# A change to a kernel

A Trainium2 kernel in raw Bass. Each change is traced through the code before it is run; then its result is given, and at the end why.

## The inputs

From the reference program:

~~~python
kernel_name = 'mk_adaln_ffn_d2_seqx_r8_590d56'
~~~

The reference program's inputs, by name, type and shape:

~~~text
x: float32 [16, 128, 256]
cond_2048: float32 [16, 256]
L0_cond_Wq: float32 [128, 128]
L0_cond_Wo: float32 [128, 128]
L0_ffn_lut: float32 [16]
L0_ffn_gate_idx: int32 [688, 256]
L0_ffn_up_idx: int32 [688, 256]
L0_ffn_down_idx: int32 [256, 688]
L1_cond_W_emb: float32 [256, 512]
L1_cond_b_emb: float32 [512]
L1_cond_g_norm: float32 [256]
L1_cond_W_qkv: float32 [256, 768]
L1_cond_g_q: float32 [16]
L1_cond_g_k: float32 [16]
L1_cond_W_out: float32 [256, 256]
L1_ffn_Wr: float32 [256, 4]
L1_ffn_br: float32 [4]
L1_ffn_Wg: float32 [4, 256, 1024]
L1_ffn_Wu: float32 [4, 256, 1024]
L1_ffn_Wd: float32 [4, 1024, 256]
~~~

## The kernel

This version passes the check below. Parts that the changes do not touch are left out, as marked.

~~~python
from contextlib import ExitStack
import numpy as np
import concourse.bass as bass
from concourse import mybir
F32 = mybir.dt.float32
BF16 = mybir.dt.bfloat16
I32 = mybir.dt.int32
ALU = mybir.AluOpType
ACT = mybir.ActivationFunctionType
AX = mybir.AxisListType
P = 128
B, D, T = 16, 128, 256
KT = T // P
# ... lines 14 to 16 left out
INTER = 688
MT = -(-INTER // P)
MLAST = INTER - (MT - 1) * P
LUT = 16
H1, DK1 = 16, 16
EPS = 1e-6
E, FF = 4, 1024
FT = FF // P
TOK = B * D
CH = 512
TPC = CH // P
SLOTS = TOK // P + E - 1
ROW = 2 * T + 1
# ... lines 30 to 40 left out
C_ID, C_TRI, C_EV, C_SEL = 0, P, 2 * P, 2 * P + 1
# ... lines 42 to 46 left out
NEWTON = 3
# ... lines 48 to 68 left out
def program(nc, x, cond, condT, consts, wqT, woT, lut, idx_all, w_emb, b_emb, g_norm, w_qkv, g_q, g_k,
            w_out, w_outT, w_r, b_r, w_all, out, tok_x, tok_r, idx_low):
    with ExitStack() as ctx:
        def sb(name, shape, dt=F32):
            return ctx.enter_context(nc.sbuf_tensor(name, shape, dt))
        def sem(name):
            return ctx.enter_context(nc.semaphore(name))
        PA, PB, PC, PD = (ctx.enter_context(nc.psum_tensor(n, [P, 1024], F32)) for n in ("PA", "PB", "PC", "PD"))
        cst = sb("cst", [P, C_N])
        ident = cst[:, C_ID:C_ID + P]
# ... lines 79 to 81 left out
        rows = sb("rows", [P, B, ROW])
# ... lines 83 to 101 left out
        xall = f32(B, T).rearrange("p (b t) -> p b t", b=B)
# ... lines 103 to 117 left out
        h_hi = bf(MT, CH).rearrange("p (m t) -> p m t", m=MT)
        h_lo = bf(MT, CH).rearrange("p (m t) -> p m t", m=MT)
# ... lines 120 to 123 left out
        def w0d(w, m):
            n = P if m < MT - 1 else MLAST
            o = 2 * GCOLS + m * T
            return w[0:n, o:o + T]
# ... lines 128 to 165 left out
        hf = wst[:, 1, :].rearrange("p (n t) -> p n t", n=2)
# ... lines 167 to 170 left out
        gcol = sb("gcol", [P, KT, B])
        scol = sb("scol", [P, KT, B])
        wqkv = sb("wqkv", [P, KT, 3 * T])
        gqk = sb("gqk", [P, 2, DK1])
        gg = sb("gg", [P, DK1])
        gb = sb("gb", [P, 1])
        w2 = sb("w2", [P, KT, T + E])
        w2T = sb("w2T", [P, KT, T])
        wr = sb("wr", [P, KT, E])
        br = sb("br", [P, E])
        sqx = sb("sqx", [P, T])
# ... lines 182 to 187 stand in the diff
        ms = sb("ms", [P, 2 * H1])
        rs = sb("rs", [P, 2 * H1])
        qk_raw = part([P, 2, H1, DK1])
        qk = part([P, 2, H1, DK1])
        q4 = part([P, H1, 4, DK1], BF16)
        k4 = part([P, H1, 4, DK1], BF16)
        qT = part([P, 1024], BF16)
        kT = part([P, 1024], BF16)
        v1 = vu[:].rearrange("p a k h d -> p a (k h) d")
        rden1 = sb("rden1", [P, H1])
        cq1 = part([P, H1 * HS])
# ... lines 199 to 231 left out
        S = {}
# ... lines 233 to 235 left out
        new("warm", "x", "x_mid", "x_rest", "mk0", "mk1", "present", "minus_row", "wo1", "cst", "ck", "wq", "lut", "small3", "wqkv", "idx", "idxc", "idxs", "hot0", "hot1", "hot_first0", "hot_first1", "pad", "keep", "kept", "wkept", "ones", "init", "sel", "kprep",
# ... lines 237 to 239 left out
            "g", "sil", "u", "hf", "hh", "hl", "dn", "x1",
            "w2a", "w2r", "w2", "emb", "gcol", "gg", "gb", "gmx",
            "ssq", "rstd", "nwx", "xr", "xt3", "xnT", "qkv", "sq", "raw", "mean", "ms", "nw", "qkn", "qg", "h4", "l4",
            "qT", "qTe", "kTe", "s3", "e3", "v1", "c3", "cq1", "rd3", "on", "oT", "t3", "te3", "lg",
            "wst00", "wst10", "wst20", "wst01", "wst11", "wst21", "wsh0", "wsh1", "wsl0", "wsl1", "wsl2",
            "rv", "r", "rx", "rp", "te", "slot", "rows", "asel", "bsel", "inv", "tokn",
            "xld0", "xld1", "res0", "res1", "tT", "th", "tl", "gu", "gs", "uu", "hm", "hT", "hTh", "hTl", "y", "yo", "so0", "so1")
        def unless_first(engine, semaphore, count):
            if not (isinstance(count, int) and count <= 0):
                engine.wait_ge(semaphore, count)
        def hot_rows(c):
            return idx_low[:, bass.ds(c * LHOT, LHOT)].unsqueeze(1).broadcast_to([LG, LUT, LHOT])
        block = ctx.enter_context(nc.Block())
        LAST = B - 1
        U = B // 2
        @block.sync
        def _(sp):
            def load_x(b, par):
                sp.dma_start(xs[:, par, :], x[bass.ds(b, 1)].rearrange("b d t -> d (b t)")).then_inc(S[f"xs{par}"], 16)
            def load_mask(b, par):
                if not (isinstance(b, int) and b < 2):
                    sp.wait_ge(S["present"], b - 1)
                sp.dma_start(mk[:, par, :], cond[bass.ds(b, 1), :].broadcast_to([P, T])).then_inc(S[f"mk{par}"], 16)
            sp.dma_start(xall[:, 0:2], x[0:2].rearrange("b d t -> d b t")).then_inc(S["x"], 16)
# ... lines 264 to 268 left out
            sp.dma_start(xall[:, 2:4], x[2:4].rearrange("b d t -> d b t")).then_inc(S["x_mid"], 16)
# ... lines 270 to 272 left out
            sp.dma_start(xall[:, 4:B], x[4:B].rearrange("b d t -> d b t")).then_inc(S["x_rest"], 16)
# ... lines 274 to 285 left out
            sp.wait_ge(S["x1"], B)
            sp.wait_ge(S["pad"], 32)
            sp.dma_start(tok_r[0:TOK, 0:T].rearrange("(b p) t -> p b t", p=P), rows[:, :, T:2 * T]).then_inc(S["keep"], 16)
# ... lines 289 to 309 left out
            sp.wait_ge(S["rows"], 1)
            sp.dma_start(tok_r[0:TOK, T:REST].rearrange("(b p) t -> p b t", p=P), rows[:, :, 2 * T:ROW], allow_slow_non_contiguous=True).then_inc(S["wkept"], 16)
        @block.gpsimd
        def _(pool):
# ... lines 314 to 364 left out
            pool.dma_start(wqkv[:], w_qkv.rearrange("(k p) n -> p k n", p=P)).then_inc(S["wqkv"], 16)
# ... lines 366 to 370 left out
            pool.dma_start(tok_x[TOK:TOK + 1, :], pad[:, 0:T]).then_inc(S["pad"], 16)
            pool.dma_start(tok_r[TOK:TOK + 1, :], pad).then_inc(S["pad"], 16)
            pool.wait_ge(S["x1"], B)
# ... lines 374 to 383 left out
            def gather_in(j):
                if j >= 2:
                    pool.wait_ge(S["tT"], j - 1)
                pool.indirect_dma_start(xin[:, j % 2, :], None, tok_x,
                                        bass.IndirectOffsetOnAxis(ap=tokn[:, j:j + 1], axis=0)).then_inc(S[f"xld{j % 2}"], 16)
            def gather_rest(j):
                if j >= 2:
                    pool.wait_ge(S["yo"], j - 1)
                pool.indirect_dma_start(xres[:, j % 2, :], None, tok_r,
                                        bass.IndirectOffsetOnAxis(ap=tokn[:, j:j + 1], axis=0)).then_inc(S[f"res{j % 2}"], 16)
# ... lines 394 to 417 left out
        def _(act):
# ... lines 419 to 425 left out
            def high(b):
                act.wait_ge(S["pp"], b + 1)
                unless_first(act, S["pq"], 2 * b)
                nc.scalar.copy(ph[:], PA[:, 0:T]).then_inc(S["ph"], 1)
            def stacks(b, par, h):
# ... lines 431 to 435 left out
                nc.scalar.copy(qs[:, par, o].rearrange("p (n t) -> p n t", n=2), both[:, :, 0, :]).then_inc(S["k3"], 1)
# ... lines 437 to 444 left out
            def exps(b, c, s):
                unless_first(act, S["ctx"], b)
                act.wait_ge(S["st"], 8 * b + 2 * c + (1 - s) + 1)
                o = slice(s * 512, (s + 1) * 512)
                nc.scalar.activation(probs[:, c, o], PC[:, o], ACT.Exp, scale=SCALE0).then_inc(S["ex"], 1)
            def context_out(b):
                act.wait_ge(S["wo"], b + 1)
                unless_first(act, S["cl"], b)
                nc.scalar.copy(c_out, PD[:, T:2 * T]).then_inc(S["c"], 1)
            def looked_up(c):
                act.wait_ge(S["lmm"], c + 1)
                nc.scalar.copy(w0t[:, :, bass.ds(c * LCOLS, LCOLS)], PD[:, 512:1024].rearrange("p (h c) -> p h c", h=2)
# ... lines 457 to 465 left out
            def body(i, par, before=True, after=True):
                if before:
# ... lines 468 to 478 left out
                if before:
# ... lines 480 to 482 left out
                if before:
# ... lines 484 to 487 left out
            body(1, 1, before=False)
            body(2, 0)
            with act.Fori(1, U - 1) as u:
# ... lines 491 to 503 left out
                    context_out(LAST - 1)
            for c in range(LAST, LCH):
                looked_up(c)
            context_out(LAST)
            def sum_squares(b):
                act.wait_ge(S["x1"], b + 1)
                unless_first(act, S["ssq"], b)
# ... lines 511 to 521 stand in the diff
                    if m >= 2:
                        act.wait_ge(S["hf"], MT * c + m - 1)
                    else:
                        unless_first(act, S["hf"], MT * c)
                    nc.scalar.activation(sil[0:n, m % 2, :], g, ACT.Silu).then_inc(S["sil"], 1)
# ... lines 527 to 560 stand in the diff
                unless_first(act, S["qT"], 2 * b)
                unless_first(act, S["l4"], 2 * b)
                nc.scalar.copy(q4[:, :, 0:2, :], qk[:, 0].unsqueeze(2).broadcast_to([P, H1, 2, DK1])).then_inc(S["h4"], 1)
                act.wait_ge(S["qkn"], 2 * b + 2)
                nc.scalar.copy(k4[:, :, 0::2, :], qk[:, 1].unsqueeze(2).broadcast_to([P, H1, 2, DK1])).then_inc(S["h4"], 1)
            def exps1(b, par, c):
                act.wait_ge(S["s3"], 2 * b + c + 1)
                if not (isinstance(b, int) and b < 2):
                    act.wait_ge(S["c3"], b - 1)
                nc.scalar.activation(probs[:, 2 * par + c, :], PA[:], ACT.Exp, scale=DK1 ** -0.5, bias=gb[:]
                                     ).then_inc(S["e3"], 1)
            def qT_out(b):
                act.wait_ge(S["qT"], 2 * b + 1)
                unless_first(act, S["s3"], 2 * b)
                nc.scalar.copy(qT, PC[:, 0:512].bitcast(BF16)).then_inc(S["qTe"], 1)
            def result(b):
# ... lines 577 to 585 stand in the diff
                if after:
                    squares(i + 1)
                qT_out(i)
                if after >= 2:
                    scaled(i + 2)
                exps1(i, par, 0)
                if after:
                    values1(i + 1, 1 - par)
                if after >= 2:
                    modulated(i + 2)
# ... lines 596 to 610 stand in the diff
            body1(LAST - 1, 0, after=1)
            body1(LAST, 1, after=0)
            result(LAST - 1)
            result(LAST)
            act.wait_ge(S["rx"], 1)
            nc.scalar.activation(ex[:], ex[:], ACT.Exp).then_inc(S["rx"], 1)
            def x_high(j, par):
                act.wait_ge(S["tT"], j + 1)
                nc.scalar.copy(xT_hi[:, par, :], PD[:, 0:T]).then_inc(S["th"], 1)
# ... lines 620 to 623 left out
            def h_high(j):
                act.wait_ge(S["hT"], j + 1)
                unless_first(act, S["y"], j)
                nc.scalar.copy(hT_hi, PC[:]).then_inc(S["hTh"], 1)
# ... lines 628 to 637 left out
            with act.Fori(1, (SLOTS - 2) // 2) as u:
# ... lines 639 to 644 left out
        def _(pe):
            mm = nc.tensor.matmul
# ... lines 647 to 651 left out
            def project(b, par):
                pe.wait_ge(S["xm"], b + 1)
                unless_first(pe, S["k3"], 4 * b)
                mm(PA[:, 0:T], wq1[:], xm[:, par, :], start=True, stop=True).then_inc(S["pp"], 1)
            def place(b, par, h):
# ... lines 657 to 662 left out
                def part(k, n, low):
                    r = slice((2 * h + n) * HS, (2 * h + n + 1) * HS)
                    return mm(PA[:, n * 512 + k * T:n * 512 + (k + 1) * T], sel[r, k, low].rearrange("p s d g -> p (s d g)"),
# ... lines 666 to 670 left out
                for n in range(2):
                    r = slice((2 * h + n) * HS, (2 * h + n) * HS + 1)
                    ins = mm(PA[:, n * 512 + T:n * 512 + 2 * T], minus_row[r, :], present[r, par, :],
# ... lines 674 to 713 left out
            def look_up(c, par, parts=range(4)):
                if 0 in parts:
                    pe.wait_ge(S["onehot"], c + 1)
                    pe.wait_ge(S["q2"], min(c + 2, B) if isinstance(c, int) else c + 2)
                    if isinstance(c, int) and c >= LAST:
                        pe.wait_ge(S["w0"], c)
                bank = PD[:, 512:1024].rearrange("p (h c) -> p h c", h=2)
# ... lines 721 to 733 left out
            def outputs0(b):
                pe.wait_ge(S["ct"], b + 1)
                pe.wait_ge(S["vu"], min(b + 2, B) if isinstance(b, int) else b + 2)
                for qt in range(KT):
                    ins = mm(PD[:, T + qt * P:T + (qt + 1) * P], cT[:, qt * P:(qt + 1) * P], wo1[:], start=True, stop=True)
                ins.then_inc(S["wo"], 1)
# ... lines 740 to 751 left out
            def body(i, par, half, before=True, after=True):
# ... lines 753 to 763 left out
                if before:
                    look_up(i - 2, par, range(0, 1))
                pair(1, 1)
                if before:
# ... lines 768 to 771 left out
                if before:
                    outputs0(i - 2)
                pair(2, 1)
                if before:
# ... lines 776 to 783 left out
            body(1, 1, 0, before=False)
# ... lines 785 to 787 left out
            with pe.Fori(1, U - 1) as u:
# ... lines 789 to 791 left out
            for c in range(4):
# ... lines 793 to 797 left out
                if c == 1:
                    outputs0(LAST - 1)
# ... lines 800 to 804 left out
            def norm_and_router():
                pe.wait_ge(S["small3"], 16 * 9)
                pe.wait_ge(S["ck"], 16)
                pe.wait_ge(S["ex"], 8 * B)
                for m in range(4):
                    for kt in range(KT):
                        ins = mm(PC[:, m * B:(m + 1) * B], wemb[:, kt, m * P:(m + 1) * P], ck[:, kt, :],
                                 start=(kt == 0), stop=(kt == KT - 1))
                ins.then_inc(S["emb"], 1)
                pe.wait_ge(S["w2a"], 2 * KT)
                for m in range(KT):
                    for kt in range(KT):
                        ins = mm(PC[:, 512 + m * E:512 + (m + 1) * E], w2T[:, kt, m * P:(m + 1) * P], wr[:, kt, :],
# ... lines 818 to 827 stand in the diff
                        o = bank[:, (m % 2) * 512:(m % 2 + 1) * 512]
                        k = 0
                        for kt in range(KT):
                            for w, v in ((w0_hi, c_hi), (w0_hi, c_lo), (w0_lo, c_hi)):
                                ins = mm(o, w0(w, which, kt, m), v[:, kt, tok], start=(k == 0), stop=(k == 3 * KT - 1))
                                k += 1
                        ins.then_inc(S[done], 1)
# ... lines 835 to 882 stand in the diff
                    unless_first(pe, S[done], b)
                    bank = PC[:, n * 512:(n + 1) * 512].bitcast(BF16)
                    for pr in range(H1 // 2):
                        ins = pe.transpose(bank[:, pr * P:(pr + 1) * P],
                                           src[:, 2 * pr:2 * pr + 2].rearrange("p h s d -> p (h s d)"), identb[:])
                    ins.then_inc(S["qT"], 1)
            def scores1(b, c):
                pe.wait_ge(S["qTe"], b + 1)
                pe.wait_ge(S["kTe"], b + 1)
                unless_first(pe, S["e3"], 2 * b + c)
                for s in range(2):
                    r = slice(64 * s, 64 * s + 64)
                    for n in range(4):
                        pr = 4 * c + n
                        ins = mm(PA[:, s * 512 + n * P:s * 512 + (n + 1) * P], kT[r, pr * P:(pr + 1) * P],
                                 qT[r, pr * P:(pr + 1) * P], start=True, stop=True)
                ins.then_inc(S["s3"], 1)
            def contexts1(b, par):
                pe.wait_ge(S["v1"], b + 1)
                unless_first(pe, S["cq1"], b)
                pe.wait_ge(S["e3"], 2 * b + 2)
                for c in range(2):
                    for s in range(2):
                        for n in range(GROUP):
                            o = s * 512 + n * P
                            ins = mm(PD[n * HS:(n + 1) * HS, (2 * s + c) * P:(2 * s + c + 1) * P],
                                     v1[:, par, 8 * c + 2 * n + s, :], probs[:, 2 * par + c, o:o + P], start=True, stop=True)
                ins.then_inc(S["c3"], 1)
            def outputs(b):
# ... lines 912 to 914 left out
                for kt in range(KT):
                    ins = mm(PD[:, 512:512 + T + E], oT[:, kt, :], w2[:, kt, :], start=(kt == 0), stop=(kt == KT - 1))
                ins.then_inc(S["t3"], 1)
            def body1(i, par, before=True, after=2):
                if after >= 1:
                    queries_keys(i + 1)
                turn(i)
                if before:
                    contexts1(i - 1, 1 - par)
                scores1(i, 0)
                if after >= 1:
                    values1(i + 1)
                if after >= 2:
                    turn_x(i + 2)
# ... lines 929 to 938 stand in the diff
                body1(2 * u, 0)
                body1(2 * u + 1, 1)
            body1(LAST - 1, 0, after=1)
            body1(LAST, 1, after=0)
            contexts1(LAST, 1)
            outputs(LAST)
            pe.wait_ge(S["r"], 1)
            flat = oh[:].rearrange("p b e -> p (b e)")
            mm(PA[:, 0:B * E], cst[:, C_TRI:C_TRI + P], flat, start=True, stop=True)
            mm(PB[:, 0:B * E], ones[:], flat, start=True, stop=True).then_inc(S["rp"], 1)
            pe.wait_ge(S["bsel"], 2)
            for b in range(B):
                if b % (B // 2) == 0:
                    pe.wait_ge(S["asel"], 2 * b // B + 1)
                ins = mm(PC[:, 0:2 * SLOTS], asel[:, b, :], bsel[:, b].rearrange("p a j -> p (a j)"), start=(b == 0), stop=(b == B - 1))
# ... lines 954 to 957 left out
            def tile_in(j, half, par):
                pe.wait_ge(S[f"xld{par}"], 16 * (half + 1))
                unless_first(pe, S["tl"], j)
                for kt in range(KT):
                    ins = pe.transpose(PD[:, kt * P:(kt + 1) * P], xin[:, par, kt * P:(kt + 1) * P], ident)
                ins.then_inc(S["tT"], 1)
            def gate_up(j, par, e, bank, w_hi, w_lo, free, done):
                pe.wait_ge(S["tl"], j + 1)
                unless_first(pe, S[free], j)
                for n in range(2):
                    k = 0
                    for kt in range(KT):
                        o = bass.ds(e * (KT * FF) + (kt * FF + n * 512), 512)
                        xo = slice(kt * P, (kt + 1) * P)
                        for v, w in ((xT_hi, w_hi), (xT_hi, w_lo), (xT_lo, w_hi)):
                            ins = mm(bank[:, n * 512:(n + 1) * 512], v[:, par, xo], w[:, o], start=(k == 0), stop=(k == 3 * KT - 1))
                            k += 1
                ins.then_inc(S[done], 1)
            def turn_h(j):
                pe.wait_ge(S["hm"], j + 1)
                unless_first(pe, S["hTl"], j)
                for f in range(FT):
                    ins = pe.transpose(PC[:, f * P:(f + 1) * P], hh[:, f * P:(f + 1) * P], ident)
                ins.then_inc(S["hT"], 1)
            def down(j, e):
                pe.wait_ge(S["hTh"], j + 1)
                pe.wait_ge(S["hTl"], j + 1)
                unless_first(pe, S["yo"], j)
                k = 0
                for f in range(FT):
                    o = bass.ds(e * (FT * T) + f * T, T)
                    for v, w in ((hT_hi, wd_hi), (hT_hi, wd_lo), (hT_lo, wd_hi)):
                        ins = mm(PD[:, 512:512 + T], v[:, f * P:(f + 1) * P], w[:, o], start=(k == 0), stop=(k == 3 * FT - 1))
                        k += 1
                ins.then_inc(S["y"], 1)
            def expert_of(j):
                return pe.value_load(te[0:1, bass.ds(j, 1)], min_val=0, max_val=E - 1)
            def tile(j, half, par, more=True):
                gate_up(j, par, expert_of(j), PA, wg_hi, wg_lo, "gs", "gu")
                turn_h(j - 1)
                gate_up(j, par, expert_of(j), PB, wu_hi, wu_lo, "hm", "uu")
                if more:
                    tile_in(j + 1, half + par, 1 - par)
                down(j - 1, expert_of(j - 1))
# ... lines 1002 to 1015 left out
        def _(dve):
# ... lines 1017 to 1030 left out
            v.tensor_copy(identb[:], ident).then_inc(S["init"], 1)
# ... lines 1032 to 1059 left out
            def max_columns(b):
                cols = mcol.rearrange("p q r (s m) -> p r s q m", s=2)
                unless_first(dve, S["mt"], b)
                v.tensor_copy(mcol[:, :, :, ROW_ABSENT::64].rearrange("p q r s -> p q (r s)"),
                              nbig[:, :, bass.ds(b, 1)].broadcast_to([P, KT, 2 * PAIRS])).then_inc(S["mc"], 1)
# ... lines 1065 to 1069 left out
            def add_max(b, par):
                dve.wait_ge(S["mt"], b + 1)
                v.tensor_tensor(qs[:, par, :], PD[:, 512:1024].bitcast(BF16), qs[:, par, :], ALU.add).then_inc(S["q2"], 1)
            def normalise(b, step):
                if step == 0:
                    dve.wait_ge(S["ctx"], b + 1)
                    v.transpose(cq, PD[:, 0:2 * T]).then_inc(S["cq"], 1)
# ... lines 1077 to 1089 left out
            def body(i, par, half, before=True, after=True):
                if before:
                    normalise(i - 2, 0)
                maximum(i, 0, 0)
                if before:
# ... lines 1095 to 1097 left out
                if before:
# ... lines 1099 to 1117 left out
            body(1, 1, 0, before=False)
            body(2, 0, 0)
            with dve.Fori(1, U - 1) as u:
# ... lines 1121 to 1130 left out
            for kt in range(KT):
                v.tensor_tensor(w2[:, kt, kt * P:(kt + 1) * P], w2[:, kt, kt * P:(kt + 1) * P], ident, ALU.add
                                ).then_inc(S["w2a"], 1)
                v.tensor_tensor(w2T[:, kt, kt * P:(kt + 1) * P], w2T[:, kt, kt * P:(kt + 1) * P], ident, ALU.add
# ... lines 1135 to 1139 left out
            v.tensor_scalar(gb[:], gb[:], -(DK1 ** 0.5), None, ALU.mult).then_inc(S["gb"], 1)
            dve.wait_ge(S["emb"], 1)
            for kt in range(KT):
                v.tensor_scalar(gcol[:, kt, :], PC[:, kt * B:(kt + 1) * B], bemb[:, kt:kt + 1], 1.0, ALU.add, ALU.add
                                ).then_inc(S["gcol"], 1)
                v.tensor_scalar(scol[:, kt, :], PC[:, (KT + kt) * B:(KT + kt + 1) * B], bemb[:, KT + kt:KT + kt + 1], None,
                                ALU.add).then_inc(S["gcol"], 1)
            dve.wait_ge(S["gcol"], 4)
            for kt in range(KT):
                v.tensor_scalar(gcol[:, kt, :], gcol[:, kt, :], gnorm[:, kt:kt + 1], None, ALU.mult).then_inc(S["gcol"], 1)
# ... lines 1150 to 1160 stand in the diff
                    unless_first(dve, S["hl"], k if m == 0 else k - 1)
                    v.tensor_tensor(hf[0:n, m % 2, :], PB[0:n, (m % 2) * 512:(m % 2 + 1) * 512], sil[0:n, m % 2, :],
# ... lines 1163 to 1177 stand in the diff
                return v.tensor_scalar(y.bitcast(I32), y.bitcast(I32), -1.0, float(RSQRT), ALU.mult, ALU.add)
            def square(t, y):
                return v.scalar_tensor_tensor(out=t, in0=y, scalar=-0.5, in1=y, op0=ALU.mult, op1=ALU.mult)
            def times(t, x):
# ... lines 1182 to 1201 stand in the diff
                v.tensor_copy(kT, PC[:, 512:1024].bitcast(BF16)).then_inc(S["kTe"], 1)
            STEPS = 2 + 3 * NEWTON
            def mean_squares(b):
                dve.wait_ge(S["sq"], b + 1)
                v.tensor_reduce(ms[:], sq.rearrange("p (h d) -> p h d", d=DK1), AX.X, ALU.add).then_inc(S["mean"], 1)
                dve.wait_ge(S["mean"], b + 1)
                v.tensor_scalar(ms[:], ms[:], EPS, None, ALU.add).then_inc(S["ms"], 1)
            def factors(b, k):
                if k == 0:
                    dve.wait_ge(S["ms"], b + 1)
                else:
                    dve.wait_ge(S["nw"], STEPS * b + k)
                if k == 0:
                    step = guess(rs[:], ms[:])
                elif k == 1:
                    step = guess_end(rs[:])
                elif k % 3 == 2:
                    step = square(newt[:], rs[:])
                elif k % 3 == 0:
                    step = times(newt[:], ms[:])
                else:
                    step = better(rs[:], newt[:])
                step.then_inc(S["nw"], 1)
            def scaled_qk(b):
                dve.wait_ge(S["raw"], b + 1)
                dve.wait_ge(S["nw"], STEPS * b + STEPS)
                unless_first(dve, S["h4"], 2 * b)
                unless_first(dve, S["l4"], 2 * b)
                for n in range(2):
                    v.tensor_tensor(qk[:, n], qk_raw[:, n],
                                    rs[:, n * H1:(n + 1) * H1].unsqueeze(2).broadcast_to([P, H1, DK1]), ALU.mult
                                    ).then_inc(S["qkn"], 1)
                dve.wait_ge(S["qkn"], 2 * b + 1)
                v.tensor_tensor(qk[:, 0], qk[:, 0], gg[:].unsqueeze(1).broadcast_to([P, H1, DK1]), ALU.mult
                                ).then_inc(S["qg"], 1)
            def low_parts(b):
                dve.wait_ge(S["h4"], 2 * b + 1)
                v.tensor_tensor(q4[:, :, 2:4, :], qk[:, 0].unsqueeze(2).broadcast_to([P, H1, 2, DK1]), q4[:, :, 0:2, :],
                                ALU.subtract).then_inc(S["l4"], 1)
                dve.wait_ge(S["h4"], 2 * b + 2)
                v.tensor_tensor(k4[:, :, 1::2, :], qk[:, 1].unsqueeze(2).broadcast_to([P, H1, 2, DK1]), k4[:, :, 0::2, :],
                                ALU.subtract).then_inc(S["l4"], 1)
            def contexts_by_token(b):
                dve.wait_ge(S["c3"], b + 1)
                v.transpose(cq1, PD[:, 0:H1 * HS]).then_inc(S["cq1"], 1)
            def denominators(b):
                dve.wait_ge(S["cq1"], b + 1)
                v.reciprocal(rden1[:], cq1.rearrange("p (n d) -> p n d", d=HS)[:, :, DK1]).then_inc(S["rd3"], 1)
            def quotients(b):
                dve.wait_ge(S["rd3"], b + 1)
                v.tensor_tensor(cn1.rearrange("p (n s d) -> p s n d", s=2, d=DK1),
                                cq1.rearrange("p (s n d) -> p s n d", s=2, d=HS)[:, :, :, 0:DK1],
                                rden1[:].rearrange("p (s n) -> p s n", s=2).unsqueeze(3).broadcast_to([P, 2, H1 // 2, DK1]),
# ... lines 1255 to 1259 left out
            def logits(b):
                dve.wait_ge(S["te3"], b + 1)
                v.tensor_tensor(lg[:, bass.ds(b, 1), :], PD[:, 512 + T:512 + T + E].unsqueeze(1), br[:].unsqueeze(1), ALU.add
                                ).then_inc(S["lg"], 1)
            def weight_low(u, n, par, half):
# ... lines 1265 to 1267 left out
                o = bass.ds(u * PIECE + n * SUB, SUB)
                v.tensor_tensor(all_lo[:, o], wst[:, n, par * SUB:(par + 1) * SUB], all_hi[:, o], ALU.subtract
                                ).then_inc(S[f"wsl{n}"], 1)
            def body1(i, par, half, results=True, before=True, after=True):
                if after:
                    mean_squares(i + 1)
                kT_out(i)
                weight_low(i, 0, par, half)
                if after:
                    factors(i + 1, 0)
                if results:
                    logits(i - 2)
                if after:
                    factors(i + 1, 1)
                if before:
                    contexts_by_token(i - 1)
                if after:
                    factors(i + 1, 2)
                if before:
                    denominators(i - 1)
                if after:
                    factors(i + 1, 3)
                if after:
                    factors(i + 1, 4)
                if before:
                    quotients(i - 1)
                if after:
                    factors(i + 1, 5)
                    factors(i + 1, 6)
                if before:
                    quotients_by_column(i - 1)
                if after:
                    factors(i + 1, 7)
                    factors(i + 1, 8)
                    factors(i + 1, 9)
                    factors(i + 1, 10)
                    scaled_qk(i + 1)
                weight_low(i, 1, par, half)
# ... lines 1306 to 1317 stand in the diff
                body1(2 * u + 1, 1, u)
            body1(LAST - 1, 0, U - 1)
            body1(LAST, 1, U - 1, after=False)
            logits(LAST - 1)
            contexts_by_token(LAST)
            denominators(LAST)
            quotients(LAST)
            quotients_by_column(LAST)
# ... lines 1326 to 1332 left out
            wide = lmx[:].unsqueeze(2).broadcast_to([P, B, E])
# ... lines 1334 to 1344 left out
            done(v.tensor_reduce(es[:], ex[:], AX.X, ALU.add))
            v.reciprocal(rows[:, :, 2 * T], es[:]).then_inc(S["rows"], 1)
            dve.wait_ge(S["rp"], 1)
            done(v.tensor_copy(tot[:], PB[:, 0:B * E].rearrange("p (b e) -> p e b", e=E)))
            for e in range(E):
                done(v.tensor_tensor_scan(run[:, e, :], ones[:, 0:B], tot[:, e, :], 0.0, ALU.mult, ALU.add))
            done(v.tensor_scalar(cnt[:], run[:, :, B - 1], float(P - 1), None, ALU.add))
# ... lines 1352 to 1354 left out
            for e in range(1, E):
                done(v.tensor_tensor(first[:, e:e + 1], first[:, e - 1:e], ntile[:, e - 1:e], ALU.add))
            done(v.tensor_tensor(place[:], run[:].rearrange("p e b -> p b e"), tot[:].rearrange("p e b -> p b e"), ALU.subtract))
            done(v.tensor_tensor(place[:], PA[:, 0:B * E].rearrange("p (b e) -> p b e", e=E), place[:], ALU.add))
            done(v.scalar_tensor_tensor(out=place[:], in0=first[:].unsqueeze(1).broadcast_to([P, B, E]), scalar=float(P),
                                        in1=place[:], op0=ALU.mult, op1=ALU.add))
            done(v.tensor_tensor(place[:], place[:], oh[:], ALU.mult))
            done(v.tensor_reduce(slotf[:], place[:], AX.X, ALU.add))
# ... lines 1363 to 1365 left out
            done(v.tensor_tensor(eq, cst[:, C_ROWS:C_ROWS + SLOTS].unsqueeze(1).broadcast_to([P, B, SLOTS]),
                                 tile_of[:].unsqueeze(2).broadcast_to([P, B, SLOTS]), ALU.is_equal))
            v.tensor_tensor(bsel[:, :, 0, :], eq, cst[:, C_BV:C_BV + B].unsqueeze(2).broadcast_to([P, B, SLOTS]), ALU.mult
                            ).then_inc(S["bsel"], 1)
            v.tensor_scalar(bsel[:, :, 1, :], eq, cst[:, C_T:C_T + 1], None, ALU.mult).then_inc(S["bsel"], 1)
            for h in range(2):
                o = slice(h * B // 2, (h + 1) * B // 2)
                v.tensor_tensor(asel[:, o], cst[:, C_R:C_R + P].unsqueeze(1).broadcast_to([P, B // 2, P]),
                                within[:, o].unsqueeze(2).broadcast_to([P, B // 2, P]), ALU.is_equal).then_inc(S["asel"], 1)
            tiles = cst[:, C_ROWS:C_ROWS + SLOTS]
            done(v.tensor_scalar(tef[:], tiles, first[:, 1:2], None, ALU.is_ge))
            for e in range(2, E):
                done(v.scalar_tensor_tensor(out=tef[:], in0=tiles, scalar=first[:, e:e + 1], in1=tef[:], op0=ALU.is_ge,
                                            op1=ALU.add))
            v.tensor_copy(te[:], tef[:]).then_inc(S["te"], 1)
            dve.wait_ge(S["inv"], 1)
            done(v.tensor_copy(eq[:, 0, :], PC[:, 0:SLOTS]))
            v.scalar_tensor_tensor(out=tokn[:], in0=PC[:, SLOTS:2 * SLOTS], scalar=float(TOK), in1=eq[:, 0, :], op0=ALU.add,
                                   op1=ALU.add).then_inc(S["tokn"], 1)
            def x_low(j, par):
                dve.wait_ge(S["th"], j + 1)
                v.tensor_tensor(xT_lo[:, par, :], PD[:, 0:T], xT_hi[:, par, :], ALU.subtract).then_inc(S["tl"], 1)
            def hidden(j):
# ... lines 1389 to 1391 left out
                v.tensor_tensor(hh, PB[:], gs, ALU.mult).then_inc(S["hm"], 1)
            def h_low(j):
                dve.wait_ge(S["hTh"], j + 1)
                unless_first(dve, S["y"], j)
                v.tensor_tensor(hT_lo, PC[:], hT_hi, ALU.subtract).then_inc(S["hTl"], 1)
            def result(j, par, half, back):
# ... lines 1398 to 1401 left out
                v.scalar_tensor_tensor(out=yo[:, par, :], in0=PD[:, 512:512 + T], scalar=xres[:, par, T:T + 1],
                                       in1=xres[:, par, 0:T], op0=ALU.mult, op1=ALU.add).then_inc(S["yo"], 1)
# ... lines 1404 to 1421 left out
def kernel(x, cond_2048, L0_cond_Wq, L0_cond_Wo, L0_ffn_lut, L0_ffn_gate_idx, L0_ffn_up_idx, L0_ffn_down_idx,
# ... lines 1423 to 1429 left out
    down = np.asarray(L0_ffn_down_idx).T
    down = np.concatenate([down, np.zeros((MT * P - INTER, T), down.dtype)])
# ... lines 1432 to 1457 left out
~~~

## The check

Each version is built for the chip and then run in the instruction-level simulator with its race detector on. The run must end, and the outputs must be finite and agree with the reference within bounds. A version can fail by a data race, a semaphore race, a deadlock, NaN or inf, wrong values, a read of memory that it has not written, or a refusal by the build. The simulator fills memory that was never written with NaN and refuses most reads of bytes that still belong to an earlier tile.

## Change 1, to the kernel above

~~~diff
--- before.py
+++ after.py
@@ -182,6 +182,7 @@
         ssq = sb("ssq", [P, B])
         rstd = sb("rstd", [P, B])
         newt = sb("newt", [P, 2 * H1])
+        newx = sb("newx", [P, B])
         xr = part([P, T])
         xnT = part([P, KT, P])
         sq = part([P, 2 * T])
@@ -511,11 +512,8 @@
                 fixed()
                 nc.scalar.activation(sqx[:].unsqueeze(1), rows[:, bass.ds(b, 1), T:2 * T], ACT.Square,
                                      scale=T ** -0.5, accum_out=ssq[:, bass.ds(b, 1)]).then_inc(S["ssq"], 1)
-            def gate_chunk(c, before=True):
+            def gate_chunk(c, between):
                 for m in range(MT):
-                    if m == MT // 2 and before:
-                        for t in range(TPC):
-                            sum_squares(TPC * (c - 1) + t)
                     n = P if m < MT - 1 else MLAST
                     g = PA[0:n, (m % 2) * 512:(m % 2 + 1) * 512]
                     act.wait_ge(S["g"], MT * c + m + 1)
@@ -527,34 +525,30 @@
                     act.wait_ge(S["hf"], MT * c + m + 1)
                     unless_first(act, S["dn"], MT * c)
                     nc.scalar.copy(h_hi[0:n, m, :], hf[0:n, m % 2, :]).then_inc(S["hh"], 1)
-            gate_chunk(0, before=False)
-            with act.Fori(1, TOK // CH) as c:
-                gate_chunk(c)
-            for t in range(TPC):
-                sum_squares(B - TPC + t)
+                    between(m)
             def scaled(b):
                 unless_first(act, S["xt3"], b)
                 fixed()
                 nc.scalar.activation(xr.unsqueeze(1), rows[:, bass.ds(b, 1), T:2 * T], ACT.Copy, scale=rstd[:, bass.ds(b, 1)]
                                      ).then_inc(S["xr"], 1)
-            def modulated(b):
+            def modulated(b, bank=PB):
                 act.wait_ge(S["xt3"], b + 1)
                 unless_first(act, S["qkv"], 2 * b)
                 fixed()
                 for kt in range(KT):
-                    nc.scalar.activation(xnT[:, kt, :], PB[:, 512 + kt * P:512 + (kt + 1) * P], ACT.Identity,
+                    nc.scalar.activation(xnT[:, kt, :], bank[:, 512 + kt * P:512 + (kt + 1) * P], ACT.Identity,
                                          scale=gcol[:, kt, bass.ds(b, 1)], bias=scol[:, kt, bass.ds(b, 1)]).then_inc(S["xnT"], 1)
-            def squares(b):
+            def squares(b, bank=PB):
                 act.wait_ge(S["qkv"], 2 * b + 1)
                 unless_first(act, S["mean"], b)
-                nc.scalar.activation(sq, PB[:, 0:512], ACT.Square, scale=DK1 ** -0.5).then_inc(S["sq"], 1)
+                nc.scalar.activation(sq, bank[:, 0:512], ACT.Square, scale=DK1 ** -0.5).then_inc(S["sq"], 1)
                 unless_first(act, S["qkn"], 2 * b)
-                nc.scalar.copy(qk_raw.rearrange("p a h d -> p (a h d)"), PB[:, 0:512]).then_inc(S["raw"], 1)
-            def values1(b, par):
+                nc.scalar.copy(qk_raw.rearrange("p a h d -> p (a h d)"), bank[:, 0:512]).then_inc(S["raw"], 1)
+            def values1(b, par, bank=PB):
                 act.wait_ge(S["qkv"], 2 * b + 2)
                 if not (isinstance(b, int) and b < 2):
                     act.wait_ge(S["c3"], b - 1)
-                nc.scalar.copy(v1[:, par, :, 0:DK1], PB[:, 512:512 + T].rearrange("p (h d) -> p h d", h=H1)
+                nc.scalar.copy(v1[:, par, :, 0:DK1], bank[:, 512:512 + T].rearrange("p (h d) -> p h d", h=H1)
                                ).then_inc(S["v1"], 1)
             def high_parts(b):
                 act.wait_ge(S["qg"], b + 1)
@@ -577,9 +571,31 @@
                 act.wait_ge(S["t3"], b + 1)
                 fixed()
                 nc.scalar.copy(rows[:, bass.ds(b, 1), 0:T], PD[:, 512:512 + T].unsqueeze(1)).then_inc(S["te3"], 1)
+            def totals(c):
+                for t in range(TPC):
+                    sum_squares(TPC * c + t)
+            def earlier(c):
+                return lambda m: totals(c - 1) if m == MT // 2 - 1 else None
+            def meanwhile3(m):
+                if m == 0:
+                    act.wait_ge(S["gcol"], 6)
+                    act.wait_ge(S["rstd"], 2 + 3 * NEWTON)
+                    scaled(0)
+                if m == 1:
+                    modulated(0, PD)
+                if m == 2:
+                    squares(0, PD)
+                    scaled(1)
+                if m == 3:
+                    values1(0, 0, PD)
+                    totals(2)
+                if m == 4:
+                    modulated(1, PD)
+            gate_chunk(0, lambda m: None)
+            gate_chunk(1, earlier(1))
+            gate_chunk(2, earlier(2))
+            gate_chunk(3, meanwhile3)
             act.wait_ge(S["gb"], 1)
-            act.wait_ge(S["gcol"], 6)
-            act.wait_ge(S["rstd"], 2 + 3 * NEWTON)
             def body1(i, par, before=True, after=2):
                 if before:
                     result(i - 2)
@@ -596,15 +612,11 @@
                 exps1(i, par, 1)
                 if after:
                     high_parts(i + 1)
-            scaled(0)
-            modulated(0)
-            scaled(1)
-            squares(0)
-            values1(0, 0)
-            modulated(1)
             high_parts(0)
             body1(0, 0, before=False)
+            totals(3)
             body1(1, 1, before=False)
+            act.wait_ge(S["rstd"], 2 * (2 + 3 * NEWTON))
             with act.Fori(1, U - 1) as u:
                 body1(2 * u, 0)
                 body1(2 * u + 1, 1)
@@ -818,10 +830,10 @@
                                  start=(kt == 0), stop=(kt == KT - 1))
                 ins.then_inc(S["w2r"], 1)
             pe.wait_ge(S["w0"], LCH)
-            def chunk(c):
+            def chunk(c, between):
                 pe.wait_ge(S["ch"], TPC * c + TPC)
                 pe.wait_ge(S["cl"], TPC * c + TPC)
-                tok = bass.ds(c * CH, CH)
+                tok = slice(c * CH, (c + 1) * CH)
                 def up(m):
                     for which, bank, done in ((0, PA, "g"), (1, PB, "u")):
                         unless_first(pe, S["hf"], MT * c + max(m - 1, 0))
@@ -835,48 +847,62 @@
                 def down(m):
                     n = P if m < MT - 1 else MLAST
                     pe.wait_ge(S["hl"], MT * c + m + 1)
-                    if m == 0 and isinstance(c, int):
-                        pe.wait_ge(S["c"], B)
+                    if m == 0 and c == 0:
                         pe.wait_ge(S["gcol"], 4)
                         pe.wait_ge(S["w2"], 1)
                     elif m == 0:
                         pe.wait_ge(S["x1"], TPC * c)
                     for t in range(TPC):
-                        o = (PC, PD)[t // 2][:, (t % 2) * 512:(t % 2) * 512 + T]
+                        o = PC[:, t * T:(t + 1) * T]
                         for k, (v, w) in enumerate(((h_hi, w0_hi), (h_hi, w0_lo), (h_lo, w0_hi))):
                             ins = mm(o, v[0:n, m, t * P:(t + 1) * P], w0d(w, m), start=(m == 0 and k == 0),
                                      stop=(m == MT - 1 and k == 2))
                     ins.then_inc(S["dn"], 1)
-                up(0)
-                if isinstance(c, int):
-                    outputs0(LAST)
-                    norm_and_router()
-                for m in range(1, MT):
+                for m in range(MT):
                     up(m)
-                    down(m - 1)
+                    if m > 0:
+                        down(m - 1)
+                    between(m)
                 down(MT - 1)
-            chunk(0)
-            with pe.Fori(1, TOK // CH) as c:
-                chunk(c)
             pe.wait_ge(S["w2"], 1)
             pe.wait_ge(S["wqkv"], 16)
-            def turn_x(b):
+            def turn_x(b, bank=PB):
                 pe.wait_ge(S["xr"], b + 1)
                 unless_first(pe, S["v1"], b)
                 for kt in range(KT):
-                    ins = pe.transpose(PB[:, 512 + kt * P:512 + (kt + 1) * P], xr[:, kt * P:(kt + 1) * P], ident)
+                    ins = pe.transpose(bank[:, 512 + kt * P:512 + (kt + 1) * P], xr[:, kt * P:(kt + 1) * P], ident)
                 ins.then_inc(S["xt3"], 1)
-            def queries_keys(b):
+            def queries_keys(b, bank=PB):
                 pe.wait_ge(S["xnT"], 2 * b + 2)
                 unless_first(pe, S["raw"], b)
                 for kt in range(KT):
-                    ins = mm(PB[:, 0:512], xnT[:, kt, :], wqkv[:, kt, 0:512], start=(kt == 0), stop=(kt == KT - 1))
+                    ins = mm(bank[:, 0:512], xnT[:, kt, :], wqkv[:, kt, 0:512], start=(kt == 0), stop=(kt == KT - 1))
                 ins.then_inc(S["qkv"], 1)
-            def values1(b):
+            def values1(b, bank=PB):
                 pe.wait_ge(S["xnT"], 2 * b + 2)
                 for kt in range(KT):
-                    ins = mm(PB[:, 512:512 + T], xnT[:, kt, :], wqkv[:, kt, 512:768], start=(kt == 0), stop=(kt == KT - 1))
+                    ins = mm(bank[:, 512:512 + T], xnT[:, kt, :], wqkv[:, kt, 512:768], start=(kt == 0), stop=(kt == KT - 1))
                 ins.then_inc(S["qkv"], 1)
+            def meanwhile0(m):
+                if m == 0:
+                    outputs0(LAST)
+                    norm_and_router()
+            def meanwhile3(m):
+                if m == 0:
+                    pe.wait_ge(S["c"], B)
+                    pe.wait_ge(S["w2"], 1)
+                    pe.wait_ge(S["wqkv"], 16)
+                    turn_x(0, PD)
+                if m == 1:
+                    queries_keys(0, PD)
+                if m == 2:
+                    values1(0, PD)
+                if m == 3:
+                    turn_x(1, PD)
+            chunk(0, meanwhile0)
+            chunk(1, lambda m: None)
+            chunk(2, lambda m: None)
+            chunk(3, meanwhile3)
             def turn(b):
                 for n, (src, done) in enumerate(((q4, "qTe"), (k4, "kTe"))):
                     pe.wait_ge(S["l4"], 2 * b + n + 1)
@@ -929,10 +955,8 @@
                 scores1(i, 1)
                 if before:
                     outputs(i - 1)
-            turn_x(0)
-            queries_keys(0)
-            values1(0)
-            turn_x(1)
+            pe.wait_ge(S["hf"], MT * (TOK // CH))
+            pe.wait_ge(S["x1"], B)
             body1(0, 0, before=False)
             body1(1, 1)
             with pe.Fori(1, U - 1) as u:
@@ -1150,11 +1174,11 @@
             dve.wait_ge(S["w2r"], 1)
             v.tensor_copy(w2[:, :, T:T + E], PC[:, 512:512 + KT * E].rearrange("p (k e) -> p k e", k=KT)).then_inc(S["w2"], 1)
             dve.wait_ge(S["gcol"], 6)
-            def hidden_chunk(c):
+            def hidden_chunk(c, between):
                 for m in range(MT):
                     n = P if m < MT - 1 else MLAST
                     k = MT * c + m
-                    if isinstance(c, int) and m == 1:
+                    if k == 1:
                         dve.wait_ge(S["cl"], B)
                     dve.wait_ge(S["sil"], k + 1)
                     dve.wait_ge(S["u"], k + 1)
@@ -1163,15 +1187,12 @@
                                     ALU.mult).then_inc(S["hf"], 1)
                     dve.wait_ge(S["hh"], k + 1)
                     v.tensor_tensor(h_lo[0:n, m, :], hf[0:n, m % 2, :], h_hi[0:n, m, :], ALU.subtract).then_inc(S["hl"], 1)
+                    between(m)
                 dve.wait_ge(S["dn"], MT * c + MT)
-                for t in range(TPC):
-                    b = TPC * c + t
-                    v.tensor_tensor(rows[:, bass.ds(b, 1), T:2 * T],
-                                    (PC, PD)[t // 2][:, (t % 2) * 512:(t % 2) * 512 + T].unsqueeze(1),
-                                    xall[:, bass.ds(b, 1), :], ALU.add).then_inc(S["x1"], 1)
-            hidden_chunk(0)
-            with dve.Fori(1, TOK // CH) as c:
-                hidden_chunk(c)
+                for t in range(0, TPC, 2):
+                    o = slice(TPC * c + t, TPC * c + t + 2)
+                    v.tensor_tensor(rows[:, o, T:2 * T], PC[:, t * T:(t + 2) * T].rearrange("p (b t) -> p b t", b=2),
+                                    xall[:, o, :], ALU.add).then_inc(S["x1"], 2)
             def guess(y, x):
                 return v.tensor_scalar(y.bitcast(I32), x.bitcast(I32), 1, None, ALU.arith_shift_right)
             def guess_end(y):
@@ -1182,20 +1203,26 @@
                 return v.tensor_tensor(t, t, x, ALU.mult)
             def better(y, t):
                 return v.scalar_tensor_tensor(out=y, in0=t, scalar=1.5, in1=y, op0=ALU.add, op1=ALU.mult)
-            dve.wait_ge(S["ssq"], B)
-            v.tensor_scalar(ssq[:], ssq[:], EPS, None, ALU.add).then_inc(S["nwx"], 1)
-            dve.wait_ge(S["nwx"], 1)
-            guess(rstd[:], ssq[:]).then_inc(S["rstd"], 1)
-            dve.wait_ge(S["rstd"], 1)
-            guess_end(rstd[:]).then_inc(S["rstd"], 1)
-            for n in range(NEWTON):
-                dve.wait_ge(S["rstd"], 3 * n + 2)
-                square(newt[:, 0:B], rstd[:]).then_inc(S["rstd"], 1)
-                dve.wait_ge(S["rstd"], 3 * n + 3)
-                times(newt[:, 0:B], ssq[:]).then_inc(S["rstd"], 1)
-                dve.wait_ge(S["rstd"], 3 * n + 4)
-                better(rstd[:], newt[:, 0:B]).then_inc(S["rstd"], 1)
-            dve.wait_ge(S["rstd"], 2 + 3 * NEWTON)
+            HALVES = 2 + 3 * NEWTON
+            def row_scales(h, steps):
+                o = slice(h * B // 2, (h + 1) * B // 2)
+                for k in steps:
+                    if k == 0:
+                        dve.wait_ge(S["ssq"], (h + 1) * B // 2)
+                        v.tensor_scalar(ssq[:, o], ssq[:, o], EPS, None, ALU.add).then_inc(S["nwx"], 1)
+                        dve.wait_ge(S["nwx"], h + 1)
+                        guess(rstd[:, o], ssq[:, o]).then_inc(S["rstd"], 1)
+                        continue
+                    dve.wait_ge(S["rstd"], h * HALVES + k)
+                    if k == 1:
+                        step = guess_end(rstd[:, o])
+                    elif k % 3 == 2:
+                        step = square(newx[:, o], rstd[:, o])
+                    elif k % 3 == 0:
+                        step = times(newx[:, o], ssq[:, o])
+                    else:
+                        step = better(rstd[:, o], newx[:, o])
+                    step.then_inc(S["rstd"], 1)
             def kT_out(b):
                 dve.wait_ge(S["qT"], 2 * b + 2)
                 unless_first(dve, S["s3"], 2 * b)
@@ -1306,12 +1333,27 @@
                 if after:
                     low_parts(i + 1)
                 weight_low(i, 2, par, half)
-            mean_squares(0)
-            for k in range(STEPS):
-                factors(0, k)
-            scaled_qk(0)
+            def meanwhile2(m):
+                if m == 4:
+                    row_scales(0, range(6))
+                if m == 5:
+                    row_scales(0, range(6, HALVES))
+            def meanwhile3(m):
+                if m == 3:
+                    mean_squares(0)
+                    for k in range(4):
+                        factors(0, k)
+                if m == 4:
+                    for k in range(4, STEPS):
+                        factors(0, k)
+                    scaled_qk(0)
+            hidden_chunk(0, lambda m: None)
+            hidden_chunk(1, lambda m: None)
+            hidden_chunk(2, meanwhile2)
+            hidden_chunk(3, meanwhile3)
             low_parts(0)
             body1(0, 0, 0, results=False, before=False)
+            row_scales(1, range(HALVES))
             body1(1, 1, 0, results=False)
             with dve.Fori(1, U - 1) as u:
                 body1(2 * u, 0, u)
~~~

### Trace

1. The diff, in order.
 - `newx` [P,16] fp32 is added to SBUF.
 - Act: `gate_chunk(c, between)` runs a callback after each `hh`. The Fori becomes four static chunks. `scaled`, `modulated`, `squares` and `values1` for rows 0 and 1 move into chunk 3 and read PD. `totals(3)` sits after `body1(0)`, and a wait `rstd >= 22` is added.
 - PE: `chunk(c, between)` is static. `down` now accumulates into `PC[:, t*T:(t+1)*T]` instead of one bank of PC or PD per t. Row 0 and 1 turns and projections move to PD in chunk 3. The waits `hf >= 24` and `x1 >= 16` come before `body1(0)`.
 - DVE: `hidden_chunk` gets a callback. x1 is added two rows at a time with an increment of 2. Row scales are computed in halves on `newx`. `mean_squares(0)`, `factors(0, k)` and `scaled_qk(0)` move into chunk 3.

2. `newx`: B*4 = 64 bytes per partition. `square(newx[:, o], rstd[:, o])` writes each half before `times` and `better` read it. That closes its first use.

3. Row scale counts, with HALVES = 11. Half 0: k=0 waits `ssq >= 8` and raises `nwx` to 1 and `rstd` to 1. k=1 waits 1, k=2 waits 2, and k=10 waits 10 and gives 11. Half 1 starts with `nwx` 2 and ends at 22. The op order (k%3 = 2 square, 0 times, 1 better) matches the removed loop. Act waits 11 before `scaled(0)` and 22 before `scaled(4)`. Rows 2 and 3 need only half 0. Counts agree.

4. Can DVE starve waiting for `ssq >= 8` in chunk 2 at m=4? MT = 6, so `earlier` fires at m=2. Act chunk 1 does rows 0..3 and chunk 2 does rows 4..7, the latter needing `x1 >= 8`. That value comes from DVE at the end of chunk 1 (4 chunk-0 rows, then 2+2). Act m=2 precedes the `sil` DVE needs at m=4. No cycle.

5. Chunk 3 handshakes. PE m=0: `up(0)`, then `turn_x(0, PD)` waits `xr >= 1`. Act m=0 needs `g >= 19` and `hf >= 19`, both supplied from `up(0)`, then emits `xr`. PE m=1: `queries_keys(0)` waits `xnT >= 2`, from Act m=1, whose `g >= 20` comes from `up(1)`, already issued. PE m=2: `values1(0)`. PE m=3: `turn_x(1)` waits `xr >= 2` (Act m=2) and `v1 >= 1` (Act m=3, which needs `g >= 22` from the already issued `up(3)`). Act m=4: `modulated(1)` waits `xt3 >= 2` and `qkv >= 2`. DVE m=3 waits `sq >= 1` from Act m=2, and m=4 needs `raw >= 1`. No cycle appears.

6. Is PD free for these? `outputs0(LAST)` writes `PD[:, T:2*T]` and Act reads it for `c`; PE waits `c >= B` first. The upper half was last read by `looked_up`, closed by `pe.wait_ge(S["w0"], LCH)`. `values1(0, PD)` overwrites the turned row after `xnT >= 2`. `contexts1(0)` later writes the lower bank; PE has passed `raw >= 1` in `queries_keys(1)`, so both Act reads are finished. `outputs(0)` follows `xnT >= 4` and `v1 >= 2`. Ordered.

7. Hand-over to PB, PA and PC after chunk 3: `hf >= 24` means the last PB reads and, through `sil`, the last PA reads are over. `x1 >= 16` means PC was evacuated before `turn(0)`. Closed.

8. `down` and its banks. With T = 256 and fp32, a bank is 512 columns. t=0 takes columns 0..255 and t=1 takes 256..511, both bank 0; t=2 and t=3 share bank 1. Previously t=0..3 had PC bank 0, PC bank 1, PD bank 0 and PD bank 1. Is the start flag still safe? It is `start=(m == 0 and k == 0)`, inside the loop over t, and the groups stay open from m=0 to m=5. The Trainium skill's PSUM page says such a first matmul clears the written bits of the whole 2 KiB bank on the quadrants written, and that a later matmul without the flag overwrites where the bit is clear.

9. Run it for chunk 0. m=0, t=0: k=0 clears bank 0 and sets the bits of 0..255; k=1 and k=2 add. m=0, t=1: k=0 has start, clears bank 0 again including 0..255, then sets 256..511. The data of t=0 stays but its bits are clear. m=1, t=0, k=0: start is False and the bits are clear, so `h_hi*w0_hi` for m=1 overwrites the m=0 sum. k=1 and k=2 add, and m=2..5 accumulate normally. m=1, t=1 finds its bits set and adds properly. t=2 loses m=0 the same way to t=3. The last trip, m=5, stops a sum holding only m=1..5.

10. Does another line repair it? Nothing re-adds m=0, and no single-start arrangement per bank exists. All three products of m=0, 128 of the 688 hidden columns, vanish for rows 0, 2, 4, ... 14. Both chunk 0 and chunk 3 do so, since the start test does not depend on c. The bytes are finite and ordered, so no race or NaN results.

11. DVE reading `PC[:, t*T:(t+2)*T]` as two rows matches that layout and stays within one bank. It waits `dn >= MT*c + MT`. PE of the next chunk waits `x1 >= TPC*c` before writing. In chunk 0 the router's PC reads are closed by `gcol >= 4` and `w2 >= 1`. The addressing is right; only the sums are not.

12. `xr`, `xnT`, `sq`, `qk_raw` come from `part`, whose lines are left out. They are now written while chunk 3 still uses `w0`, `c_hi` and `h_hi`. Whether they share bytes cannot be settled here.

13. Weighing: the overlap in step 12 is only possible. The lost m=0 term in steps 8 to 10 is certain on every schedule. It changes x1 for half the rows, which feeds the attention, the router and the residual, so a finite result far from the reference is the forecast.

Verdict before the run: it gives wrong values (chance of passing: 6 in 100).

### Result

The version deadlocked.

~~~text
DeadlockException: Deadlock detected!
simulate(): machine quiescent with 14 timeline(s) still parked — deadlock:
  Core 0: PE waits for DVE, DVE waits for PE.
  The program has branches, so an instruction said to be still to come may never run.
  Core 0: PE is stuck at I-2713 (EventSemaphore, just before kernel.py:844): s_w2 (Sem171) is 0 and must be >= 1. DVE I-6341 (TensorCopy, kernel.py:1175) would add 1, but comes 6 instructions after I-6333, where DVE is stuck.
  Core 0: DVE is stuck at I-6333 (TensorScalarPtr, kernel.py:1167): s_emb (Sem172) is 0 and must be >= 1. PE I-2741 (Matmult, kernel.
~~~

## Trying a fix

PE is parked on `s_w2 >= 1`, DVE I-6333 on `s_emb >= 1`; the message is cut at PE I-2741. Change 1 removed the calls between `down(MT - 1)` and the `w2`, `wqkv` waits before `def turn_x`, moving `chunk(0)` below them. PE thus waits for `w2` before `norm_and_router` raises `emb`, while DVE needs `emb` before its copy can raise `w2`. The `w2` wait must follow `norm_and_router`; `meanwhile3` already holds both waits, so the early pair goes. Steps 8 to 10 found a second fault, hidden by this one: two starts per PC bank. Contrary to step 10, a single-start arrangement exists: start only at even t; odd t finds clear bits and overwrites, as the Trainium skill's PSUM page allows.

~~~diff
--- before.py
+++ after.py
@@ -856,5 +856,5 @@
                         o = PC[:, t * T:(t + 1) * T]
                         for k, (v, w) in enumerate(((h_hi, w0_hi), (h_hi, w0_lo), (h_lo, w0_hi))):
-                            ins = mm(o, v[0:n, m, t * P:(t + 1) * P], w0d(w, m), start=(m == 0 and k == 0),
+                            ins = mm(o, v[0:n, m, t * P:(t + 1) * P], w0d(w, m), start=(m == 0 and k == 0 and t % 2 == 0),
                                      stop=(m == MT - 1 and k == 2))
                     ins.then_inc(S["dn"], 1)
@@ -865,6 +865,4 @@
                     between(m)
                 down(MT - 1)
-            pe.wait_ge(S["w2"], 1)
-            pe.wait_ge(S["wqkv"], 16)
             def turn_x(b, bank=PB):
                 pe.wait_ge(S["xr"], b + 1)
~~~

PE now reaches `emb`, DVE can raise `w2`, and `down(0)` still waits for it. Each PC bank gets one clear, before either of its two sums, so the m=0 products of both rows survive. The handshakes of chunk 3 and the 11 and 22 counts of `rstd` hold on recount. The remaining risk is step 12: bytes that `part` may share with chunk 3 operands, which the deadlock could have hidden. That risk is considerable but unproven. Chance of passing: 66 in 100.

The patched version stopped with an error in the simulator.

~~~text
RuntimeError: I-2884: start=False matmul into PC outside an open accumulation group in that PSUM bank (none started, already stopped, or the data belongs to another group): missing start=True?
~~~

### A second try, on top of the first

The first try's deadlock cure held, since PE ran on into PC matmuls, but its start patch fell short. The message refuses I-2884, a `start=False` matmul into PC, because no open group in that bank is its own. This is likely `down(0)` at t=1, k=0: the only open group covers columns 0..255, and 256..511 had lost their start. Restoring it would bring back the loss of steps 8 to 10. Each row therefore needs its own start, with the groups of a bank run one after the other. `h_hi` and `h_lo` have a slot per m, kept until `dn` reaches MT*(c+1). Even rows can accumulate as m advances; odd rows run wholly after the even ones stop, within `down(MT - 1)`. PC alone still suffices, so PD stays free.

~~~diff
--- before.py
+++ after.py
@@ -853,9 +853,13 @@
                     elif m == 0:
                         pe.wait_ge(S["x1"], TPC * c)
-                    for t in range(TPC):
+                    parts = [(t, m) for t in range(0, TPC, 2)]
+                    if m == MT - 1:
+                        parts += [(t, q) for t in range(1, TPC, 2) for q in range(MT)]
+                    for t, q in parts:
+                        n = P if q < MT - 1 else MLAST
                         o = PC[:, t * T:(t + 1) * T]
                         for k, (v, w) in enumerate(((h_hi, w0_hi), (h_hi, w0_lo), (h_lo, w0_hi))):
-                            ins = mm(o, v[0:n, m, t * P:(t + 1) * P], w0d(w, m), start=(m == 0 and k == 0 and t % 2 == 0),
-                                     stop=(m == MT - 1 and k == 2))
+                            ins = mm(o, v[0:n, q, t * P:(t + 1) * P], w0d(w, q), start=(q == 0 and k == 0),
+                                     stop=(q == MT - 1 and k == 2))
                     ins.then_inc(S["dn"], 1)
                 for m in range(MT):
~~~

Every group now opens with its own start, and the odd row's clear comes after the even row of its bank has stopped; it touches bits, not data. Each `down` still raises `dn` once, at its last matmul, so DVE's read and Act's reuse of `h_hi` wait for the odd rows too. `router` groups already follow each other in one PC bank this way. The sharing of `part` bytes from step 12 remains the main risk. Chance of passing: 68 in 100.

The patched version passed the check.

The last run ends the deadlock and passes; the version was not run on a chip. It cures both faults but gives up interleaving odd rows with m, and no run tested that hunk alone. "likely `down(0)` at t=1, k=0" is wrong: I-2884 lies 143 past I-2741, that matmul under 30, so the number fits `down(5)`, after t=0's stop. "Each row therefore needs its own start" is also false: one start with one late stop should likely do.

## Why change 1 failed

An engine runs its list in program order, so a wait placed ahead of the work that leads to its own increment never ends. In the starting kernel the two waits followed `chunk(0)` and the Fori, so the router had already run.

The second rule is one of groups in a PSUM bank. A start clears the whole bank's written bits on the quadrants it writes, so two open sums that share a bank and a quadrant cannot each have one. In this kernel the simulator also refuses a matmul without a start once the group in its bank and quadrants has stopped. In the first try, t = 0 carried `stop=(m == MT - 1 and k == 2)`, and t = 1 then still had three products to add in the same trip. That is where the refusal most likely fell. The starting kernel gave each row of a chunk a bank of its own, so neither flag touched another row. In the patched version the odd row starts only after the even one has stopped. On trn2 the stop flag has no observable effect, so the first try's sums should come out right there; the reordering of the second try answers only the simulator's rule.

A chip would hang on the first fault too: the Trainium skill's page on debugging hangs names unsatisfiable semaphore waits as a cause.

The trace in hindsight. No step visited the two waits left between `chunk` and `turn_x`. Step 5 found no cycle, but it covered only chunk 3, and step 4 only chunks 1 and 2; reaching them was assumed. Step 1 recorded that the chunks became static, but not that `chunk(0)` and its loop had left their place above the waits. Listing the PE's executed statements after the definition would have shown it.

Step 13 therefore ranked the lost term first, although no `down` matmul is ever reached. Steps 8 and 9 stand as a reading of the PSUM rule. Step 10 does not in full: a start on only the first matmul of a bank is enough when the groups write the same quadrants and use disjoint columns. Nor did a step weigh the stop flags: t = 0 stops in m = 5 before t = 1 adds its last products. The failing flags were not run with the waits gone.

Step 1 also overstates the move: in chunk 3 only row 0 is projected, squared and copied as values, row 1 is only scaled, turned and modulated, and `scaled` reads `rows`, not PD. The sharing of bytes that step 12 left open caused no failure in the patched version's run.

To carry over. When calls move below a context line that they used to precede, list each engine's executed statements in the new order and check that every unchanged wait still follows whatever work of its own engine leads to its increment. When open sums come to share a PSUM bank and quadrant, check the starts, and for the simulator the stop flags as well.
